# A change to a kernel

A Trainium2 kernel in raw Bass. Each change is traced through the code before it is run; then its result is given, and at the end why.

## The inputs

From the reference program:

~~~python
kernel_name = 'mk_gnn_ffn_d1_gnn_r8_0d09bc'
_drawn_inputs = setup_inputs
def setup_inputs(seed: int=0):
    np.random.seed(seed)
    _w = jnp.asarray
    def _rec_inputs():
        import jax
        import jax.numpy as jnp
        _gk = jax.random.key(seed)
        x = -0.000125 + 0.9999 * jax.random.normal(jax.random.fold_in(_gk, 1), (8192, 512), jnp.float32)
        src = jax.random.randint(jax.random.fold_in(_gk, 2), (131072,), 0, 8192, jnp.int32)
        dst = jax.random.randint(jax.random.fold_in(_gk, 3), (131072,), 0, 8192, jnp.int32)
        _o = jnp.argsort(dst, stable=True)
        src = src[_o]
        dst = dst[_o]
        edge_weight = jax.random.uniform(jax.random.fold_in(_gk, 12), (131072,), jnp.float32, 0.0, 0.999998)
        return (x, src, dst, edge_weight)
    x, src, dst, edge_weight = _rec_inputs()
    def _L0_gnn_setup():
        import jax, jax.numpy as jnp
        import numpy as np
        N_NODES = 8192
        N_EDGES = 65536
        FEAT_DIM = 512
        EMBED_DIM = 512
        key = jax.random.key(seed)
        k1, k2, k3, k4, k5 = jax.random.split(key, 5)
        x = jax.random.normal(k1, (N_NODES, FEAT_DIM), dtype=jnp.float32)
        limit = float(np.sqrt(6.0 / (EMBED_DIM + FEAT_DIM)))
        weight = jax.random.uniform(k2, (EMBED_DIM, FEAT_DIM), dtype=jnp.float32, minval=-limit, maxval=limit)
        row = jax.random.randint(k3, (N_EDGES,), 0, N_NODES, dtype=jnp.int64)
        col = jax.random.randint(k4, (N_EDGES,), 0, N_NODES, dtype=jnp.int64)
        vals = jax.random.uniform(k5, (N_EDGES,), dtype=jnp.float32)
        return {'x': x, 'weight': weight, 'row': row, 'col': col, 'vals': vals}
    _L0_gnn_all = _L0_gnn_setup()
    _L0_gnn_in = {k: v for k, v in _L0_gnn_all.items() if k in ('weight',)}
    del _L0_gnn_all
    def _L0_ffn_setup():
        import jax, jax.numpy as jnp
        import numpy as np
        MARK_AX = 0
        OP_MUL = 1
        OPCODE_BASE = 2
        ALU_LO, ALU_HI = (64, 80)
        AX_CARRY_LO, AX_CARRY_HI = (96, 112)
        OUTPUT_LO, OUTPUT_HI = (128, 144)
        NIB_A, NIB_B, RESULT, OP_START = (0, 1, 2, 3)
        GE_DIM = 160
        N_POS = 8
        N_LAYERS = 7
        OPCODE = 27
        def _decode_nibble(x16):
            return jnp.argmax(x16 > 0.5, axis=-1).astype(x16.dtype)
        key = jax.random.key(seed)
        k1, k2, k3 = jax.random.split(key, 3)
        x_bd = jax.random.uniform(k1, (4, 1024, 512), dtype=jnp.float32)
        W = jax.random.normal(k2, (N_LAYERS, GE_DIM, GE_DIM), dtype=jnp.float32) * 0.05
        b = jax.random.normal(k3, (N_LAYERS, GE_DIM), dtype=jnp.float32) * 0.01
        return {'x_bd': x_bd, 'W': W, 'b': b}
    _L0_ffn_all = _L0_ffn_setup()
    _L0_ffn_in = {k: v for k, v in _L0_ffn_all.items() if k in ('W', 'b')}
    del _L0_ffn_all
    return {'x': x, 'src': src, 'dst': dst, 'edge_weight': edge_weight, 'L0_gnn_weight': _L0_gnn_in['weight'], 'L0_ffn_W': _L0_ffn_in['W'], 'L0_ffn_b': _L0_ffn_in['b']}
def setup_inputs(seed=0):
    import zlib
    import numpy as np
    out = dict(_drawn_inputs(seed))
    spreads = {}
    factors = {}
    for name, (base, spread) in spreads.items():
        noise = np.random.default_rng([zlib.crc32(name.encode()), seed]).standard_normal(out[name].shape)
        drawn = base * np.exp(spread * noise) if base else spread * noise
        out[name] = jnp.asarray(drawn.astype(out[name].dtype))
    for name, factor in factors.items():
        out[name] = (out[name] * factor).astype(out[name].dtype)
    return out
~~~

## The kernel

This version passes the check below. Parts that the changes do not touch are left out, as marked.

~~~python
from contextlib import ExitStack
from itertools import chain, islice
import concourse.bass as bass
from concourse import mybir
F32 = mybir.dt.float32
I32 = mybir.dt.int32
I16 = mybir.dt.int16
BF16 = mybir.dt.bfloat16
ALU = mybir.AluOpType
ACT = mybir.ActivationFunctionType
AX_X = mybir.AxisListType.X
def gnn_ffn(nc, x, src, dst, edge_weight, gnn_w, ffn_w, ffn_b, out):
    P = 128
    N, D = x.shape
    E = src.shape[0]
    T = N // P
    KD = D // P
    PARTS = 4
    NC = E // (P * PARTS)
    NS = NC + T - 1
    NSP = NC + T
    AHEAD = 8
    MORE = 2 * AHEAD
    CH = PARTS * NC
    KEY = 13
    QB = (NC * P).bit_length() - 1
    RING = 8
    SR = 8
    AGG = 4
    BEHIND = 2
    TURN_SLOTS = 6
    FFN_AT = 16
    LOADS = 16
    LT = T // LOADS
    LAST_STEPS = 12
    L, G = ffn_w.shape[0], ffn_w.shape[1]
    GH = G // 2
    GP = 96
    LH = L - 2
    NT = 4
    QUARTERS = 4
    QT = T // QUARTERS
    SLOTS = QT * P
    GROUPS = QT // NT
    NH = 8
    FIRST_PACK = 2
    GS = 216
    PASSES = -(-SLOTS // GS)
    MARK_AX, OP_MUL, OPVAL = 0, 1, 2 + 27
    IN_A, IN_B, IN_OP, RESULT = 0, 1, 3 + 27, 2
    NIB0, OUT0 = 64, 128
    EPS = 1e-5
    MAGIC = float(3 << 22)
    assert N == 1 << KEY and 1 << QB == NC * P and NC + T < D and T == 64 and 32 * PARTS <= P
    def sort_slots():
        yield "pack", 0, 0
        for k in range(1, QB + 1):
            if k > 7:
                yield "turn", k, 0
                for _ in range(TURN_SLOTS):
                    yield "rest", k, 0
                yield "turned", k, 0
            yield "flip", k, 0
            for j in reversed(range(min(k, 7) if k <= 7 else 7, k) if k > 7 else range(k)):
                yield "keys", k, j
                yield "weights", k, j
            if 7 < k < QB:
                yield "turn", k, 1
                for _ in range(TURN_SLOTS):
                    yield "rest", k, 1
                yield "turned", k, 1
                for j in reversed(range(7)):
                    yield "keys", k, j
                    yield "weights", k, j
        yield "index", 0, 0
        yield "source", 0, 0
        for what in ("maxima", "counts", "rows"):
            yield what + " summed", 0, 0
            for _ in range(TURN_SLOTS):
                yield "rest", 0, 0
            yield what, 0, 0
    TURNS = 2 * (QB - 7) - 1
    SORT_SLOTS = list(sort_slots())
    ON_TENSOR = ("turn", "maxima summed", "counts summed", "rows summed")
    assert sum(what == "turn" for what, _, _ in SORT_SLOTS) == TURNS
    def plan():
        vector_times = {"pack": 6.0, "flip": 0.3, "keys": 0.6, "weights": 0.85, "turned": 1.9, "maxima": 2.5,
                        "counts": 2.0, "rows": 2.0, "index": 0.4, "source": 0.8}
        turn, tile, start = 0.9, 3.75, 24.0
        vector, tensor, n, behind, inverts, b = 3.0, start, 0, [], [], 0
        end = start + T * tile + turn * (TURNS + 3)
        head, is_open = 0, False
        for g in range(2):
            for at, (what, _, _) in enumerate(SORT_SLOTS):
                if g and vector > end - 12.0 and not is_open:
                    head = at
                    break
                if what in ON_TENSOR:
                    while n < T - 1 and tensor + tile / 2 < vector:
                        tensor, n = tensor + tile, n + 1
                    behind.append((n, g, what))
                    vector = tensor = max(vector, tensor)
                    vector, tensor = vector + turn, tensor + turn
                    is_open = True
                elif what != "rest":
                    is_open = False
                vector += vector_times.get(what, 0.0)
                inverts.append(0)
                while b < LOADS and (vector > start + (b * LT + 1) * tile or what in ON_TENSOR and b <= n // LT):
                    inverts[-1], b = inverts[-1] + 1, b + 1
        inverts[-1] += LOADS - b
        return behind, inverts, head
    BEHIND_TILE, INVERTS, HEAD = plan()
    HEAD_TURNS = sum(what == "turn" for what, _, _ in SORT_SLOTS[:HEAD])
    def slots_with_steps(g):
        left = SORT_SLOTS[HEAD if g == 0 else 0:] if g + 1 < PARTS else []
        share = {"keys": 1.0, "weights": 1.0, "turned": 1.2, "flip": 0.4, "rest": 0.5}
        room = (NS - LAST_STEPS) / max(1.0, sum(share.get(what, 0.7) for what, _, _ in left))
        found, at = [0] * NS, 0.0
        for what, _, _ in left:
            found[int(at * room)] += 1
            at += share.get(what, 0.7)
        return found
    ctx = ExitStack()
    with ctx:
        def sb(name, shape, dt=F32):
            return ctx.enter_context(nc.sbuf_tensor(name, shape, dt))
        def sem(name):
            return ctx.enter_context(nc.semaphore(name))
        h_dram = nc.dram_tensor("h_rows", [N, D], F32, kind="Internal").ap()
        x1 = sb("x1", [P, T, D])
        EARLY = 2 * LH * 2 * GP + 4 * GP + 4 * 2 * GS
        AT_S = RING * D
        AT_EARLY = AT_S + SR * P
        AT_IOTA = AT_EARLY + EARLY
        AT_DATA = AT_IOTA + N // 2
        AT_SORT = AT_DATA + PARTS * 3 * NC
        AT_TAB = AT_SORT + 3 * NC + NC // 2
        REGION = AT_TAB + NSP + NC + T
        region = sb("region", [P, REGION])
        def carver(start, end):
            at = [start]
            def carve(n, dt=F32):
                at[0] += n
                assert at[0] <= end, (at[0], end)
                v = region[:, at[0] - n:at[0]]
                return v if dt == F32 else v.bitcast(dt)
            return carve
        carve = carver(0, AT_IOTA)
        w_load = carve(KD * D).rearrange("p (k f) -> p k f", k=KD)
        wT = carve(KD * D).rearrange("p (k f) -> p k f", k=KD)
        xT = carve(2 * D).rearrange("p (s k n) -> p s k n", s=2, k=KD)
        h_out = carve(4 * D).rearrange("p (s f) -> p s f", s=4)
        junk = carve(D).bitcast(BF16).rearrange("p (s f) -> p s f", s=2)
        gathered = region[:, 0:AT_S].rearrange("p (s f) -> p s f", s=RING)
        spread = region[:, AT_S:AT_EARLY].rearrange("p (s n) -> p s n", s=SR)
        carve = carver(AT_EARLY, AT_IOTA)
        all_fwT = carve(2 * LH * 2 * GP)[0:GP, :]
        fwT = all_fwT.rearrange("p (h l e) -> p h l e", h=2, l=LH)
        all_fw_in = carve(4 * GP)[0:GP, :]
        fw_in = all_fw_in.rearrange("p (s e) -> p s e", s=2)
        act_f = carve(4 * 2 * GS)[0:GP, :].rearrange("p (b h n) -> p b h n", b=2, h=2)
        fw_load = act_f.rearrange("p b h n -> p (b h n)")[0:GH, 0:2 * LH * G].rearrange("p (h l d) -> p h l d", h=2, l=LH)
        iota_n = region[:, AT_IOTA:AT_DATA].bitcast(I16)
        carve = carver(AT_DATA, AT_SORT)
        dst_i = [carve(NC, I32) for _ in range(PARTS)]
        src_f = [carve(NC) for _ in range(PARTS)]
        weight = [carve(NC) for _ in range(PARTS)]
        carve = carver(AT_SORT, AT_TAB)
        keys = [carve(NC), carve(NC)]
        rest = carve(NC + NC // 2)
        swaps = [rest[:, i * NC // 2:(i + 1) * NC // 2].bitcast(I32) for i in range(2)]
        low_kept = rest[:, NC:NC + NC // 2]
        below = low_kept
        over = rest[0:T, 0:NSP]
        carve = carver(AT_TAB, REGION)
        tile_of = carve(NSP).bitcast(I32)
        chunk_end = carve(NC).bitcast(I32)
        tile_end = carve(T).bitcast(I32)
        carve = carver(0, AT_EARLY)
        slot_hot = carve(QT * P).rearrange("p (t n) -> p t n", t=QT)
        nib = carve(QT * 64).rearrange("p (t j) -> p t j", t=QT)
        hot = carve(NH * 2 * 16).rearrange("p (t s j) -> p t s j", t=NH, s=2)
        f_twice = carve(NH)
        f_both = carve(NH)
        f_both_i = carve(3 * NH, I32).rearrange("p (s t) -> p s t", s=3)
        f_pair = carve(2 * NH).rearrange("p (t s) -> p t s", t=NH)
        picks = carve(3 * QT).rearrange("p (t c) -> p t c", t=QT)
        mark_axis = carve(QT).rearrange("p (t c) -> p t c", t=QT)
        f_top = carve(QT * 4).rearrange("p (t g) -> p t g", t=QT)
        f_val = carve(QT * 4).rearrange("p (t g) -> p t g", t=QT)
        marked = carve(T)
        place = carve(T)
        all_sd = carve(T)
        all_rstd = carve(T)
        all_mean = carve(T)
        gain = carve(T)
        shift = carve(T)
        f_in = carve(T * 5).rearrange("p (t c) -> p t c", t=T)
        junk_b = carve(D // 2).bitcast(BF16)
        carve = carver(AT_IOTA, AT_DATA)
        wide = max(SLOTS + P, PASSES * GS)
        both = carve(wide)
        packed = both[0:GP, :]
        f_res = both[GP:GP + 1, 0:4 * GS].rearrange("p (s n) -> p s n", s=2)
        answer = carve(wide // 2)[0:1, :].bitcast(BF16)
        upto = carve(QT + 1)[0:1, :]
        starts = carve(QUARTERS * (QT + 4), I32)[0:1, :].rearrange("p (h n) -> p h n", h=QUARTERS)
        alone = carve(QUARTERS, I32)[0:1, :]
        filled = carve(1)[0:1, :]
        active = carve(QUARTERS * PASSES, I32)[0:1, :].rearrange("p (h n) -> p h n", h=QUARTERS)
        zero_row = carve(QT)[0:1, :]
# ... lines 213 to 215 left out
        before = sb("before", [P, P])
# ... lines 217 to 238 left out
        psum = ctx.enter_context(nc.psum_tensor("psum", [P, 8 * D], F32))
        banks = psum[:, 0:AGG * D].rearrange("p (t f) -> p t f", t=AGG)
        def bank(i, n=1):
            return psum[:, i * D:(i + n) * D]
        XT_BANK, LOW_BANK, KEY_BANK, WEIGHT_BANK = 4, 4, 6, 7
# ... lines 244 to 264 left out
        s_tr, s_tev, s_mm, s_hev = sem("x_transposed"), sem("xT_ready"), sem("multiplied"), sem("h_evacuated")
        s_hst = [sem(f"h_stored{u}") for u in range(4)]
        s_gat = [sem(f"rows_gathered{k}") for k in range(RING)]
        s_landed = sem("chunks_landed")
        s_free = sem("slots_free")
        s_op = sem("spreads_ready")
# ... lines 271 to 300 left out
        def counters(eng, *names):
            found = [ctx.enter_context(eng.register(name)) for name in names]
            for register in found:
                eng.reg_mov(register, 0)
            return found
        def at_least(eng, semaphore, value):
            if not (isinstance(value, int) and value == 0):
                eng.wait_ge(semaphore, value)
        def ranges(g, i):
            first, last = max(0, i - NC + 1), min(T - 1, i)
            return ({"min_val": g * T + 1 + first, "max_val": g * T + 1 + last},
                    {"min_val": g * NC + 1 + i - last, "max_val": g * NC + 1 + i - first})
        def not_below_zero(eng, loaded, wanted):
            for of, to in zip(loaded, wanted):
                eng.reg_alu(to, of, 0, ALU.max)
        def row_of(g):
            return slice(32 * g, 32 * g + 1)
        SORT_STEPS = {"pack": 2, "flip": 1, "keys": 3, "weights": 3}
        def progress(turn):
            steps = turns = buffer = 0
            for what, _, _ in SORT_SLOTS:
                if what == "turn":
                    if turns == turn:
                        break
                    turns += 1
                steps += SORT_STEPS.get(what, 0)
                buffer ^= what == "weights"
            return steps, buffer
        def normalise(eng, h):
            t = slice(h * QT, (h + 1) * QT)
            def wide(a, n):
                return a[:, t].unsqueeze(2).to_broadcast([P, QT, n])
            eng.tensor_tensor(nib, x1[:, t, NIB0:NIB0 + 64], wide(all_mean, 64), ALU.subtract)
            eng.tensor_tensor(picks[:, :, 0:2], x1[:, t, MARK_AX:MARK_AX + 2], wide(all_mean, 2), ALU.subtract)
            eng.tensor_tensor(picks[:, :, 2:3], x1[:, t, OPVAL:OPVAL + 1], wide(all_mean, 1), ALU.subtract
                              ).then_inc(s_norm, 1)
            eng.wait_ge(s_norm, 2 * h + 1)
            eng.tensor_tensor(picks, picks, wide(all_rstd, 3), ALU.mult)
            eng.tensor_tensor(nib, nib, wide(all_rstd, 64), ALU.mult).then_inc(s_norm, 1)
        @block.sync
        def _(sp):
            def load_edges(g):
                for to, given, done_by in zip((src_f[g].bitcast(I32), dst_i[g], weight[g]), (src, dst, edge_weight), s_edge[g]):
                    sp.dma_start(to, given.rearrange("(g p t) -> g p t", g=PARTS, p=P)[g]).then_inc(done_by, 16)
            def load_x(i):
                n = T // LOADS
                sp.dma_start(x1[:, i * n:(i + 1) * n, :],
                             x[i * n * P:(i + 1) * n * P, :].rearrange("(t p) f -> p t f", p=P)).then_inc(s_x[i], 16)
# ... lines 349 to 354 left out
            for n in range(T):
                sp.wait_ge(s_hev, n + 1)
                sp.dma_start(h_dram[n * P:(n + 1) * P, :], h_out[:, n % 4, :]).then_inc(s_hst[n % 4], 16)
            def load_ffn():
                sp.wait_ge(s_fz, 4)
# ... lines 360 to 375 left out
            def landed(c):
                sp.wait_ge(s_gat[c % RING], 16 * (c // RING + 1))
                sp.sem_inc(s_landed, 1)
            def free(c):
                g, i = divmod(c, NC)
                if i == 0:
                    sp.wait_ge(s_tab, g + 1)
                if i % MORE == 0:
                    sp.reg_load(ends, chunk_end[row_of(g), i:i + MORE])
                not_below_zero(sp, ends[i % MORE:i % MORE + 1], ended)
                sp.wait_ge(s_done, ended[0])
                sp.sem_inc(s_free, 1)
# ... lines 388 to 395 left out
            def store_hots(h):
                for k in range(h * (QT // NH), (h + 1) * (QT // NH)):
                    t = slice(k * NH, (k + 1) * NH)
                    sp.wait_ge(s_hot, k + 1)
                    sp.dma_start(out_v[:, t, 0:late], x1[:, t, 0:late]).then_inc(s_out, 16)
# ... lines 401 to 409 left out
        def _(pool):
# ... lines 411 to 423 left out
            for u in range(4):
                pool.wait_ge(s_hst[u], 16 * (T // 4))
            for c in range(CH):
                g, i = divmod(c, NC)
                if c >= RING:
                    pool.wait_ge(s_free, c - RING + 1)
                if i == 0:
                    pool.wait_ge(s_index, g + 1)
                pool.indirect_dma_start(
                    gathered[:, (c + 1) % RING, :], None, h_dram,
                    bass.IndirectOffsetOnAxis(ap=dst_i[g][:, i:i + 1], axis=0),
                ).then_inc(s_gat[c % RING], 16)
            for h in range(QUARTERS):
                pool.wait_ge(s_mark, h + 1)
# ... lines 438 to 443 left out
        def _(act):
# ... lines 445 to 447 left out
            def row_sum(a, func, bias, into):
                if sums[0] > 1:
                    act.wait_ge(s_sum, sums[0] - 1)
                act.activation(junk[:, sums[0] % 2, :], a, func, bias=bias, accum_out=into).then_inc(s_sum, 1)
                sums[0] += 1
# ... lines 453 to 460 left out
            def x_sums(n):
                act.wait_ge(s_x[n // LT], 16)
                row_sum(x1[:, n, :], ACT.Copy, 0.0, x_sum[:, n:n + 1])
            def x_means(b):
                act.wait_ge(s_sum, sums[0])
                act.activation(x_neg[:, b * LT:(b + 1) * LT], x_sum[:, b * LT:(b + 1) * LT], ACT.Copy, scale=-1.0 / D
                               ).then_inc(s_mean, 1)
                act.wait_ge(s_mean, b + 1)
            def x_squares(n):
                row_sum(x1[:, n, :], ACT.Square, x_neg[:, n:n + 1], x_sq[:, n:n + 1])
            def x_deviations(b):
                act.wait_ge(s_sum, sums[0])
                act.activation(x_sd[:, b * LT:(b + 1) * LT], x_sq[:, b * LT:(b + 1) * LT], ACT.Sqrt, bias=eps[:, 0:1],
                               scale=1.0 / D).then_inc(s_sd, 1)
            def w_out(k):
                act.wait_ge(s_wtr, k + 1)
                act.activation(wT[:, k, :], bank(k), ACT.Copy).then_inc(s_wev, 1)
            def xT_out(n):
                act.wait_ge(s_tr, n + 1)
                if n >= 2:
                    act.wait_ge(s_mm, n - 1)
                act.activation(xT[:, n % 2, :, :].rearrange("p k n -> p (k n)"), bank(XT_BANK + n % 2), ACT.Copy
                               ).then_inc(s_tev, 1)
            def h_rows_out(n):
                act.wait_ge(s_mm, n + 1)
                if n % LT == 0:
                    act.wait_ge(s_rstd, n // LT + 1)
                if n >= 4:
                    act.wait_ge(s_hst[n % 4], 16 * (n // 4))
                act.activation(h_out[:, n % 4, :], bank(n % 4), ACT.Copy, scale=x_rstd[:, n:n + 1]).then_inc(s_hev, 1)
            turned_out = [0, 0]
            def turn_out(g):
                turn = turned_out[g]
                turned_out[g] += 1
                buffer = progress(turn)[1]
                act.wait_ge(s_turn_k[g], turn + 1)
                act.activation(keys[buffer], turned_keys, ACT.Copy).then_inc(s_key_in[g], 1)
                act.wait_ge(s_turn_w[g], turn + 1)
                act.activation(weight[g], turned_weights, ACT.Copy).then_inc(s_wgt_in[g], 1)
            def turns_out(n):
                for tile, g, what in BEHIND_TILE:
                    if tile == n and what == "turn":
                        turn_out(g)
            def statistics():
                for b in range(LOADS):
                    for n in range(b * LT, (b + 1) * LT):
                        x_sums(n)
                        yield
                    x_means(b)
                    yield
                    for n in range(b * LT, (b + 1) * LT):
                        x_squares(n)
                        yield
                    x_deviations(b)
                    yield
            known = statistics()
            def some_statistics(units):
                for _ in range(units):
                    next(known, None)
# ... lines 520 to 533 left out
            def seed(u):
                if u >= AGG:
                    act.wait_ge(s_agg, u - AGG + 1)
                act.activation(bank((u + 1) % AGG), x1[:, u % T, :], ACT.Copy).then_inc(s_seed, 1)
# ... lines 538 to 578 left out
            def pack_tiles(h, g):
                act.wait_ge(s_place, h + 1)
                act.reg_load(base, starts[0:1, h, g * NT:(g + 1) * NT])
                act.wait_ge(s_pk, h * GROUPS + g + 1)
                for i in range(NT):
                    b = act.snap(base[i], min_val=0, max_val=SLOTS)
                    at_least(act, s_pke, h * QT + g * NT + i)
                    act.activation(packed[0:5, bass.ds(b, P)], bank(5 + 2 * (g % 2))[0:5, i * P:(i + 1) * P], ACT.Copy
                                   ).then_inc(s_pke, 1)
            def layers_of_pass(between):
                for l in range(L - 1):
                    act.reg_add(layers, layers, 1)
                    for e in range(2):
                        act.wait_ge(s_fs[e], layers)
                        act.activation(act_f[:, l % 2, e, :], bank(2 * (l % 2) + e)[0:GP, 0:2 * GS], ACT.Relu,
                                       bias=bias[:, e, l:l + 1]).then_inc(s_fa[e], 1)
                    if l in between:
                        with act.If_ne(single, 0):
                            pack_tiles(*between[l])
            for g in range(GROUPS):
                pack_tiles(0, g)
            for h in range(QUARTERS):
                act.wait_ge(s_place, h + 1)
                act.reg_load(single, alone[0:1, h:h + 1])
                layers_of_pass({FIRST_PACK + g: (h + 1, g) for g in range(GROUPS)} if h + 1 < QUARTERS else {})
                act.reg_load(go, active[0:1, h, 1:2])
                with act.If_ne(go, 0):
                    with act.Fori(1, PASSES) as g:
                        act.reg_load(go, active[0:1, h, bass.ds(g, 1)])
                        with act.If_ne(go, 0):
                            layers_of_pass({})
                    if h + 1 < QUARTERS:
                        for g in range(GROUPS):
                            pack_tiles(h + 1, g)
        @block.vector
        def _(dve):
            steps = [0]
            def step(ins):
                steps[0] += 1
                ins.then_inc(s_v, 1)
                dve.wait_ge(s_v, steps[0])
            step(dve.memset(eps[:, :], EPS))
            dve.wait_ge(s_const, 2)
            dve.tensor_copy(part_f[:, :], part_i[:, :])
            step(dve.tensor_scalar(odd_i[:, :], part_i[:, :], 1, None, ALU.bitwise_and))
            step(dve.tensor_scalar(odd_sign[:, 1:2], odd_i[:, :], 2.0, -1.0, ALU.mult, ALU.add))
            step(dve.tensor_scalar(odd_sign[:, 0:1], odd_sign[:, 1:2], -1.0, None, ALU.mult))
            def sort_edges(g):
                done = turns = now = half = 0
                def pairs(a, j):
                    v = a.rearrange("p (b s d) -> p b s d", s=2, d=1 << (j if j < 7 else j - 7))
                    return v[:, :, 0, :], v[:, :, 1, :]
                def single(a, j):
                    return a.rearrange("p (b d) -> p b d", d=1 << (j if j < 7 else j - 7))
                for what, k, j in SORT_SLOTS:
                    if what == "pack":
                        dve.wait_ge(s_edge[g][0], 16)
                        dve.tensor_scalar(keys[1].bitcast(I32), src_f[g].bitcast(I32), KEY, 0x3C000000,
                                          ALU.logical_shift_left, ALU.bitwise_or).then_inc(s_sort[g], 1)
                        dve.wait_ge(s_edge[g][1], 16)
                        dve.wait_ge(s_sort[g], 1)
                        dve.tensor_tensor(keys[0].bitcast(I32), keys[1].bitcast(I32), dst_i[g], ALU.bitwise_or
                                          ).then_inc(s_sort[g], 1)
                        dve.wait_ge(s_edge[g][2], 16)
                        done += 2
                    elif what == "flip":
                        a = keys[now]
                        dve.wait_ge(s_sort[g], done)
                        if k == 1:
                            v = a.rearrange("p (b q) -> p b q", q=4)[:, :, 2:4]
                            dve.tensor_scalar(v, v, -1.0, None, ALU.mult).then_inc(s_sort[g], 1)
                        elif k < 7:
                            u = 1 << (k - 1)
                            v = a.rearrange("p (b q) -> p b q", q=4 * u)[:, :, u:3 * u]
                            dve.tensor_scalar(v, v, -1.0, None, ALU.mult).then_inc(s_sort[g], 1)
                        elif k == 7:
                            v = a.rearrange("p (b s q) -> p b s q", s=2, q=64)
                            dve.tensor_scalar(v[:, :, 0, :], v[:, :, 0, :], odd_sign[:, 0:1], None, ALU.mult)
                            dve.tensor_scalar(v[:, :, 1, :], v[:, :, 1, :], odd_sign[:, 1:2], None, ALU.mult
                                              ).then_inc(s_sort[g], 1)
                        else:
                            u = 1 << (k - 8)
                            v = a.rearrange("p (b q) -> p b q", q=min(4 * u, NC))[:, :, u:min(3 * u, NC)]
                            dve.tensor_scalar(v, v, -1.0, None, ALU.mult).then_inc(s_sort[g], 1)
                        done += 1
                        dve.wait_ge(s_sort[g], done)
                    elif what == "keys":
                        low, high = pairs(keys[now], j)
                        to_low, to_high = pairs(keys[1 - now], j)
                        low_w, high_w = pairs(weight[g], j)
                        swap = single(swaps[half], j)
                        kept = single(low_kept, j)
                        dve.wait_ge(s_sort[g], done - 1)
                        dve.tensor_tensor(swap, low, high, ALU.is_gt).then_inc(s_sort[g], 1)
                        if turns:
                            dve.wait_ge(s_wgt_in[g], turns)
                        dve.wait_ge(s_sort[g], done)
                        dve.tensor_copy(kept, low_w).then_inc(s_sort[g], 1)
                        dve.wait_ge(s_sort[g], done + 1)
                        dve.tensor_tensor(to_low, low, high, ALU.min).then_inc(s_sort[g], 1)
                        done += 3
                    elif what == "weights":
                        dve.wait_ge(s_sort[g], done - 1)
                        dve.copy_predicated(low_w, swap, high_w).then_inc(s_sort[g], 1)
                        dve.wait_ge(s_sort[g], done)
                        dve.tensor_tensor(to_high, low, high, ALU.max).then_inc(s_sort[g], 1)
                        dve.wait_ge(s_sort[g], done + 1)
                        dve.copy_predicated(high_w, swap, kept).then_inc(s_sort[g], 1)
                        done += 3
                        now = 1 - now
                        half = 1 - half
                    elif what == "turned":
                        turns += 1
                        if turns > (TURNS, HEAD_TURNS, 0, 0)[g]:
                            dve.wait_ge(s_turn_k[g], turns)
                            dve.tensor_copy(keys[now], turned_keys).then_inc(s_key_in[g], 1)
                            dve.wait_ge(s_turn_w[g], turns)
                            dve.tensor_copy(weight[g], turned_weights).then_inc(s_wgt_in[g], 1)
                        dve.wait_ge(s_key_in[g], turns)
                    elif what == "index":
                        dve.wait_ge(s_sort[g], done)
                        dve.tensor_scalar(dst_i[g], keys[now].bitcast(I32), N - 1, None, ALU.bitwise_and
                                          ).then_inc(s_index, 1)
                    elif what == "source":
                        src_i = keys[1 - now].bitcast(I32)
                        step(dve.tensor_scalar(src_i, keys[now].bitcast(I32), KEY, N - 1,
                                               ALU.logical_shift_right, ALU.bitwise_and))
                        dve.tensor_copy(src_f[g], src_i).then_inc(s_fin[g], 1)
                    elif what == "maxima":
                        dve.wait_ge(s_stair[g], 1)
                        step(dve.tensor_reduce(top_f[:, :], turned_keys.rearrange("p (b n) -> p b n", n=P), AX_X, ALU.max))
                        step(dve.tensor_scalar(top_i[:, :], top_f[:, :].bitcast(I32), KEY + 7, T - 1,
                                               ALU.logical_shift_right, ALU.bitwise_and))
                        step(dve.tensor_copy(top_f[:, :], top_i[:, :]))
                        dve.tensor_tensor(below.rearrange("p (b t) -> p b t", t=T),
                                          iota_p[:, 0:T].unsqueeze(1).to_broadcast([P, NC // P, T]),
                                          top_f[:, :].unsqueeze(2).to_broadcast([P, NC // P, T]), ALU.is_ge
                                          ).then_inc(s_fin[g], 1)
                    elif what == "counts":
                        dve.wait_ge(s_const, 7)
                        dve.wait_ge(s_stair[g], 2)
                        step(dve.tensor_scalar(m_col[:, :], counted[0:T, T:T + 1], float(NC - 1), None, ALU.min))
                        step(dve.tensor_tensor(last_col[:, :], m_col[:, :], part_f[0:T, :], ALU.add))
                        r = row_of(g)
                        dve.scalar_tensor_tensor(tile_end[r, :], counted[r, 0:T], float(NC - 1),
                                                 iota_n[r, g * NS + 1:g * NS + 1 + T], ALU.min, ALU.add)
                        dve.tensor_scalar(over, iota_n[0:T, 0:NSP], last_col[:, 0:1], None, ALU.is_gt)
                        dve.tensor_scalar(keys[1 - now][0:T, :], iota_n[0:T, 0:NC], m_col[:, 0:1], None, ALU.is_ge
                                          ).then_inc(s_fin[g], 1)
                    elif what == "rows":
                        dve.wait_ge(s_stair[g], 3)
                        r = row_of(g)
                        for cols, summed in ((slice(0, NC), turned_keys[r, :]), (slice(NC, NSP), counted[r, 0:T])):
                            dve.tensor_scalar(tile_of[r, cols], summed, float(g * T + 1), None, ALU.add)
                        dve.scalar_tensor_tensor(chunk_end[r, :], turned_weights[r, :], float(g * NS + 1),
                                                 iota_n[r, 0:NC], ALU.add, ALU.add).then_inc(s_tab, 1)
                        dve.wait_ge(s_tab, g + 1)
                    yield what
            inverted = [0]
            def invert(b):
                dve.wait_ge(s_sd, b + 1)
                dve.reciprocal(x_rstd[:, b * LT:(b + 1) * LT], x_sd[:, b * LT:(b + 1) * LT]).then_inc(s_rstd, 1)
                inverted[0] += 1
            second = sort_edges(1)
            for what, ready in zip(chain(sort_edges(0), islice(second, HEAD)), INVERTS):
                for _ in range(ready):
                    invert(inverted[0])
            walk = counters(dve, *[f"dve_tile{k}" for k in range(MORE)])
            minus_tile, of_step = counters(dve, "dve_minus_tile", "dve_chunk")
            def build(g, i):
                if i % MORE == 0:
                    dve.reg_load(walk, tile_of[row_of(g), i:i + MORE])
                of_tile, of_chunk = ranges(g, i)
                dve.reg_alu(minus_tile, walk[i % MORE], -1, ALU.mult)
                dve.reg_alu(of_step, minus_tile, g * T + 1 + g * NC + 1 + i, ALU.add)
                tile = dve.snap(walk[i % MORE], **of_tile)
                chunk = dve.snap(of_step, **of_chunk)
                slot = g * NS + i
                if slot >= SR:
                    dve.wait_ge(s_done, slot + 1 - SR)
                dve.scalar_tensor_tensor(spread[:, slot % SR, :], iota_n[:, bass.ds((tile - (g * T + 1)) * P, P)],
                                         src_f[g][:, bass.ds(chunk - (g * NC + 1), 1)],
                                         weight[g][:, bass.ds(chunk - (g * NC + 1), 1)].to_broadcast([P, P]),
                                         ALU.is_equal, ALU.mult).then_inc(s_op, 1)
            dve.wait_ge(s_mm, T)
            for g in range(PARTS):
                following = second if g == 0 else sort_edges(g + 1)
                for i, slots in enumerate(slots_with_steps(g)):
                    build(g, i)
                    for _ in range(slots):
                        next(following)
                    if g == 0 and i == SR:
                        for u in range(4):
                            dve.wait_ge(s_hst[u], 16 * (T // 4))
                        for cleared in (all_fwT, all_fw_in, bias.rearrange("p h l -> p (h l)"), fw_out[:, :]):
                            dve.memset(cleared, 0.0).then_inc(s_fz, 1)
            go, = counters(dve, "dve_live")
            dve.wait_ge(s_ev, 2 * T)
            for cleared in (packed, answer):
                dve.memset(cleared, 0.0)
            dve.memset(zero_row[:, :], 0.0)
            dve.memset(upto[:, :], 0.0).then_inc(s_rese, 1)
            dve.memset(ones_b[:, :], 1.0).then_inc(s_x1, 1)
            dve.wait_ge(s_x1, 1)
            seq = [0]
            def done(ins):
                seq[0] += 1
                ins.then_inc(s_seq, 1)
                dve.wait_ge(s_seq, seq[0])
            dve.wait_ge(s_alldev, 1)
            dve.tensor_scalar(all_mean[:, :], all_sum[:, :], 1.0 / D, None, ALU.mult)
            dve.reciprocal(all_rstd[:, :], all_sd[:, :]).then_inc(s_ev, 1)
            dve.wait_ge(s_ev, 2 * T + 1)
            dve.tensor_scalar(gain[:, :], all_rstd[:, :], 1.0, None, ALU.add).then_inc(s_gain, 1)
            dve.scalar_tensor_tensor(shift[:, :], all_mean[:, :], -1.0, all_rstd[:, :], ALU.mult, ALU.mult
                                     ).then_inc(s_gain, 1)
            dve.wait_ge(s_gain, 2)
            feature_steps, = counters(dve, "feature_steps_wanted")
            def again(ins):
                ins.then_inc(s_ln, 1)
                dve.reg_add(feature_steps, feature_steps, 1)
                dve.wait_ge(s_ln, feature_steps)
            def find_features(h):
                t = slice(h * QT, (h + 1) * QT)
                dve.wait_ge(s_norm, 2 * h + 2)
                dve.tensor_scalar(mark_axis, picks[:, :, 0:1], 0.5, None, ALU.is_ge)
                done(dve.scalar_tensor_tensor(nib, nib, 0.5, rev[:, :].unsqueeze(1).to_broadcast([P, QT, 64]),
                                              ALU.is_gt, ALU.mult))
                dve.scalar_tensor_tensor(marked[:, t].unsqueeze(2), picks[:, :, 1:2], 0.5, mark_axis, ALU.is_ge, ALU.mult)
                dve.tensor_copy(f_in[:, t, 4:5], picks[:, :, 2:3])
                done(dve.tensor_reduce(f_top, nib.rearrange("p t (g j) -> p t g j", g=4), AX_X, ALU.max))
                done(dve.tensor_scalar(f_val, f_top, -1.0, 16.0, ALU.mult, ALU.add))
                dve.scalar_tensor_tensor(f_in[:, t, 0:4], f_top, 0.0, f_val, ALU.is_gt, ALU.mult).then_inc(s_mark, 1)
                dve.wait_ge(s_mark, h + 1)
            def place_quarter(h):
                t = slice(h * QT, (h + 1) * QT)
                dve.wait_ge(s_rank2, h + 1)
                done(dve.scalar_tensor_tensor(place[:, t], bank(7)[:, 0:QT], 1.0, marked[:, t], ALU.add, ALU.mult))
                done(dve.tensor_scalar(place[:, t], place[:, t], -1.0, None, ALU.add))
                done(dve.tensor_tensor_scan(upto[:, 1:QT + 1], bank(7)[0:1, QT:2 * QT], zero_row[:, :], 0.0, ALU.add, ALU.add))
                done(dve.tensor_copy(starts[:, h, 0:QT + 1], upto[:, :]))
                done(dve.tensor_scalar(filled[:, :], upto[:, QT:QT + 1], 1.0 / GS, None, ALU.mult))
                dve.tensor_scalar(alone[:, h:h + 1], filled[:, :], 1.0, None, ALU.is_le)
                dve.tensor_scalar(active[:, h, :], iota_p[0:1, 0:PASSES], filled[:, 0:1], None, ALU.is_lt
                                  ).then_inc(s_place, 1)
                dve.wait_ge(s_place, h + 1)
            def slot_hots(h):
                at_least(dve, s_pk, h * GROUPS)
                for g in range(GROUPS):
                    t = slice(h * QT + g * NT, h * QT + (g + 1) * NT)
                    dve.tensor_tensor(slot_hot[:, g * NT:(g + 1) * NT, :],
                                      iota_p[:, :].unsqueeze(1).to_broadcast([P, NT, P]),
                                      place[:, t].unsqueeze(2).to_broadcast([P, NT, P]), ALU.is_equal
                                      ).then_inc(s_hotf, 1)
            pass_no, = counters(dve, "results_wanted")
            def answers(h):
                def one_pass(slots):
                    dve.reg_add(pass_no, pass_no, 1)
                    dve.wait_ge(s_res, pass_no)
                    again(dve.tensor_scalar(f_res[:, 0, :], bank(4)[0:1, 0:2 * GS], b_out[:, 0:1], MAGIC, ALU.add, ALU.add))
                    again(dve.tensor_scalar(f_res[:, 1, :], f_res[:, 0, :], MAGIC, 0.0, ALU.subtract, ALU.max))
                    again(dve.tensor_scalar(f_res[:, 0, :], f_res[:, 1, :], 15.0, None, ALU.min))
                    again(dve.scalar_tensor_tensor(answer[:, slots], f_res[:, 0, GS:2 * GS], 16.0,
                                                   f_res[:, 0, 0:GS], ALU.mult, ALU.add))
                    dve.memset(f_res[:, 1, 0:1], 0.0).then_inc(s_rese, 1)
                one_pass(slice(0, GS))
                dve.reg_load(go, active[0:1, h, 1:2])
                with dve.If_ne(go, 0):
                    with dve.Fori(1, PASSES) as g:
                        dve.reg_load(go, active[0:1, h, bass.ds(g, 1)])
                        with dve.If_ne(go, 0):
                            one_pass(bass.ds(g * GS, GS))
                dve.memset(f_res[:, 1, 1:2], 0.0).then_inc(s_quarter, 1)
            def add_hots(h):
                for half in range(QT // NH):
                    k = h * (QT // NH) + half
                    t = slice(k * NH, (k + 1) * NH)
                    for g in range(NH // NT):
                        dve.wait_ge(s_sp, k * (NH // NT) + g + 1)
                        for i in range(NT):
                            n = k * NH + g * NT + i
                            last = dve.scalar_tensor_tensor(junk_b[:, i * P:(i + 1) * P], iota_p[:, :], place[:, n:n + 1],
                                                            bank(6)[:, i * P:(i + 1) * P], ALU.is_equal, ALU.mult,
                                                            accum_out=f_both[:, g * NT + i:g * NT + i + 1])
                        last.then_inc(s_spe, 1)
                    dve.wait_ge(s_spe, (k + 1) * (NH // NT))
                    done(dve.tensor_copy(f_both_i[:, 0, :], f_both[:, :]))
                    dve.tensor_scalar(f_both_i[:, 1, :], f_both_i[:, 0, :], 15, None, ALU.bitwise_and)
                    dve.tensor_scalar(f_twice[:, :], marked[:, t], 2.0, None, ALU.mult)
                    done(dve.tensor_scalar(f_both_i[:, 2, :], f_both_i[:, 0, :], 4, None, ALU.arith_shift_right))
                    done(dve.tensor_copy(f_pair.rearrange("p t s -> p s t"), f_both_i[:, 1:3, :]))
                    done(dve.tensor_tensor(hot.rearrange("p t s j -> p (t s) j"),
                                           iota_p[:, 0:16].unsqueeze(1).to_broadcast([P, 2 * NH, 16]),
                                           f_pair.rearrange("p t s -> p (t s)").unsqueeze(2).to_broadcast([P, 2 * NH, 16]),
                                           ALU.is_equal))
                    done(dve.tensor_tensor(hot.rearrange("p t s j -> p t (s j)"), hot.rearrange("p t s j -> p t (s j)"),
                                           f_twice[:, :].unsqueeze(2).to_broadcast([P, NH, 32]), ALU.mult))
                    dve.wait_ge(s_y, (k + 1) * NH)
                    dve.tensor_tensor(x1[:, t, OUT0:OUT0 + 32], x1[:, t, OUT0:OUT0 + 32],
                                      hot.rearrange("p t s j -> p t (s j)"), ALU.add).then_inc(s_hot, 1)
                    dve.wait_ge(s_hot, k + 1)
            normalise(dve, 0)
            find_features(0)
            place_quarter(0)
            slot_hots(0)
            find_features(1)
            for h in range(QUARTERS):
                if h + 1 < QUARTERS:
                    place_quarter(h + 1)
                    slot_hots(h + 1)
                if h:
                    add_hots(h - 1)
                if h + 2 < QUARTERS:
                    find_features(h + 2)
                answers(h)
            add_hots(QUARTERS - 1)
        @block.tensor
        def _(pe):
            pe.wait_ge(s_const, 4)
            pe.wait_ge(s_wc, KD)
            for k in range(KD):
                for j in range(KD):
                    last = pe.transpose(bank(k)[:, j * P:(j + 1) * P], w_load[:, j, k * P:(k + 1) * P], ident[:, :])
                last.then_inc(s_wtr, 1)
            def turn_x(n):
                if n % LT == 0:
                    pe.wait_ge(s_x[n // LT], 16)
                if n >= 2:
                    pe.wait_ge(s_tev, n - 1)
                for k in range(KD):
                    last = pe.transpose(bank(XT_BANK + n % 2)[:, k * P:(k + 1) * P], x1[:, n, k * P:(k + 1) * P], ident[:, :])
                last.then_inc(s_tr, 1)
            def multiply(n):
                pe.wait_ge(s_tev, n + 1)
                if n < 4:
                    pe.wait_ge(s_wev, KD)
                else:
                    pe.wait_ge(s_hev, n - 3)
                for k in range(KD):
                    last = pe.matmul(bank(n % 4), xT[:, n % 2, k, :], wT[:, k, :], start=(k == 0), stop=(k == KD - 1))
                last.then_inc(s_mm, 1)
            def turn_edges(g, turn):
                steps, buffer = progress(turn)
                pe.wait_ge(s_sort[g], steps - 1)
                if turn or g:
                    pe.wait_ge(s_key_in[g if turn else g - 1], turn if turn else TURNS)
                for b in range(NC // P):
                    last = pe.transpose(bank(KEY_BANK)[:, b * P:(b + 1) * P], keys[buffer][:, b * P:(b + 1) * P], ident[:, :])
                last.then_inc(s_turn_k[g], 1)
                pe.wait_ge(s_sort[g], steps)
                if turn or g:
                    pe.wait_ge(s_wgt_in[g if turn else g - 1], turn if turn else TURNS)
                for b in range(NC // P):
                    last = pe.transpose(bank(WEIGHT_BANK)[:, b * P:(b + 1) * P], weight[g][:, b * P:(b + 1) * P], ident[:, :])
                last.then_inc(s_turn_w[g], 1)
            def turn_maxima(g):
                steps, buffer = progress(TURNS)
                pe.wait_ge(s_sort[g], steps)
                for b in range(NC // P):
                    last = pe.transpose(bank(KEY_BANK)[:, b * P:(b + 1) * P], keys[buffer][:, b * P:(b + 1) * P], ident[:, :])
                last.then_inc(s_stair[g], 1)
            def sum_counts(g):
                pe.wait_ge(s_fin[g], 2)
                blocks = NC // P
                for b in range(blocks):
                    pe.matmul(counted[:, 0:T], ones[:, :], below[:, b * T:(b + 1) * T],
                              start=(b == 0), stop=(b == blocks - 1))
                for b in range(blocks):
                    last = pe.matmul(counted[0:T, T:T + 1], below[:, b * T:(b + 1) * T], ones[:, 0:1],
                                     start=(b == 0), stop=(b == blocks - 1))
                last.then_inc(s_stair[g], 1)
            def sum_rows(g):
                buffer = progress(TURNS)[1]
                pe.wait_ge(s_fin[g], 3)
                pe.matmul(turned_keys, ones[0:T, :], over[:, 0:NC], start=True, stop=True)
                pe.matmul(counted[:, 0:T], ones[0:T, :], over[:, NC:NSP], start=True, stop=True)
                pe.matmul(turned_weights, ones[0:T - 1, :], keys[1 - buffer][0:T - 1, :],
                          start=True, stop=True).then_inc(s_stair[g], 1)
            turned = [0] * PARTS
            def of_sort(g, what):
                if what == "turn":
                    turn_edges(g, turned[g])
                    turned[g] += 1
                elif what == "maxima summed":
                    turn_maxima(g)
                elif what == "counts summed":
                    sum_counts(g)
                elif what == "rows summed":
                    sum_rows(g)
# ... lines 968 to 978 left out
            def add_step(g, i):
# ... lines 980 to 992 left out
                pe.matmul(banks[:, bass.ds(pe.snap(tile_wanted) % AGG, 1), :].rearrange("p t f -> p (t f)"),
                          spread[:, slot % SR, :],
                          gathered[:, bass.ds(pe.snap(chunk_wanted) % RING, 1), :].rearrange("p s f -> p (s f)"),
                          start=False, stop=True, skip_group_check=True).then_inc(s_done, 1)
            for g in range(PARTS):
# ... lines 998 to 1017 left out
            def rank_quarter(h):
                t = slice(h * QT, (h + 1) * QT)
                pe.wait_ge(s_mark, h + 1)
                if h:
                    pe.wait_ge(s_place, h)
                pe.matmul(bank(7)[:, 0:QT], before[:, :], marked[:, t], start=True, stop=True)
                pe.matmul(bank(7)[:, QT:2 * QT], ones[:, :], marked[:, t], start=True, stop=True).then_inc(s_rank2, 1)
            def pack_tiles(h, g):
                k = h * GROUPS + g
                pe.wait_ge(s_hotf, k + 1)
                if k >= 2:
                    pe.wait_ge(s_pke, (k - 1) * NT)
                for i in range(NT):
                    last = pe.matmul(bank(5 + 2 * (g % 2))[0:5, i * P:(i + 1) * P], f_in[:, k * NT + i, :],
                                     slot_hot[:, g * NT + i, :], start=True, stop=True)
                last.then_inc(s_pk, 1)
            def spread_tiles(h, g):
                pe.wait_ge(s_quarter, h + 1)
                pe.reg_load(base, starts[0:1, h, g * NT:(g + 1) * NT])
                at_least(pe, s_spe, h * GROUPS + g)
                for i in range(NT):
                    b = pe.snap(base[i], min_val=0, max_val=SLOTS)
                    last = pe.matmul(bank(6)[:, i * P:(i + 1) * P], ones_b[:, :], answer[:, bass.ds(b, P)],
                                     start=True, stop=True)
                last.then_inc(s_sp, 1)
# ... lines 1043 to 1077 left out
                def between(l):
                    if l == 0 and h + 1 < QUARTERS:
                        rank_quarter(h + 1)
                    if h and 0 <= l - FIRST_PACK < GROUPS:
                        spread_tiles(h - 1, l - FIRST_PACK)
                    if h + 1 < QUARTERS and 0 <= l - FIRST_PACK < GROUPS:
                        with pe.If_ne(single, 0):
                            pack_tiles(h + 1, l - FIRST_PACK)
# ... lines 1086 to 1097 left out
_INS = ["x", "src", "dst", "edge_weight", "L0_gnn_weight", "L0_ffn_W", "L0_ffn_b"]
def kernel(**inputs):
# ... lines 1100 to 1105 left out
    for name in _INS:
        a = _np.ascontiguousarray(inputs[name])
        arrays[f"in_{name}"] = a
        args.append(nc.dram_tensor(f"in_{name}", a.shape, _mybir.dt.from_np(a.dtype), kind="ExternalInput").ap())
    args.append(nc.dram_tensor("out_0", inputs["x"].shape, _mybir.dt.float32, kind="ExternalOutput").ap())
# ... lines 1111 to 1114 left out
~~~

## The check

Each version is built for the chip and then run in the instruction-level simulator with its race detector on. The run must end, and the outputs must be finite and agree with the reference within bounds. A version can fail by a data race, a semaphore race, a deadlock, NaN or inf, wrong values, a read of memory that it has not written, or a refusal by the build. The simulator fills memory that was never written with NaN and refuses most reads of bytes that still belong to an earlier tile.

## Change 1, to the kernel above

~~~diff
--- before.py
+++ after.py
@@ -24,7 +24,7 @@
     CH = PARTS * NC
     KEY = 13
     QB = (NC * P).bit_length() - 1
-    RING = 8
+    RING = 11
     SR = 8
     AGG = 4
     BEHIND = 2
~~~

### Trace

1. The diff has one hunk: `RING = 8` becomes 11.
   - Directly touched: the `s_gat` list, the `c % RING` and `(c + 1) % RING` indices, and the `s_free` threshold.
   - Through `AT_S = RING * D`: the starts of `spread`, the early FFN weights, `iota_n`, the edge data, sort buffers and tables, plus `REGION`. The first carver, `carver(0, AT_IOTA)`, still packs from 0.

2. Slot protocol. The gather for chunk c writes slot `(c + 1) % RING` and posts on `s_gat[c % RING]`.
   - c=0 uses slot 1, c=10 slot 0, c=11 slot 1 again, and c=1023 slot 1 (1024 = 93·11 + 1).
   - `landed` waits for `16 * (c // RING + 1)`: 16 at c=0, 32 at c=11, 1504 at c=1023 on `s_gat[0]`. Each matches its own semaphore's count.
   - Reuse: c=11 waits `s_free` >= 1, which is chunk 0 freed.
   - `ranges` gives chunk numbers starting at `g * NC + 1`, and PE reads `pe.snap(chunk_wanted) % RING`, so chunk 0 is read at slot 1. Writer and reader agree. `add_step` is partly left out, and the page text does not say how a register modulo 11 is lowered; nothing rests on it here.

3. Space. D=512, NC=256, T=64, NSP=320.
   - EARLY = 1920 + 384 + 1728 = 4032 words.
   - AT_S = 5632, AT_EARLY = 6656, AT_IOTA = 10688, AT_DATA = 14784, AT_SORT = 17856, AT_TAB = 18752, REGION = 19392 words = 77568 bytes.
   - `x1` is 64·512·4 = 131072 bytes. Together they take 208640.
   - The Trainium skill (SBUF) gives about 208 KiB usable, which leaves about 4,200. `before` takes 512. The remaining declarations (constants, statistics columns) are mostly left out, so the total cannot be closed. A build refusal stays possible but is not shown.

4. What do the moved early buffers now share? The first carver fixes, in words:
   - `w_load` 0–2048, `wT` 2048–4096, `xT` 4096–5120.
   - `h_out` 5120–7168, in four slots starting at 5120, 5632, 6144 and 6656.
   - `junk` 7168–7680.

   With RING=8, `gathered` was 0–4096 and `spread` 4096–5120, exactly over `xT`. With RING=11, `gathered` is 0–5632 (over `w_load`, `wT`, `xT` and `h_out` slot 0), and `spread` is 5632–6656, exactly over `h_out` slots 1 and 2.

5. Is the wider `gathered` ordered behind `xT` and `h_out` slot 0? Pool runs `pool.wait_ge(s_hst[u], 16 * (T // 4))` for all four u before the first gather. That is 256 on each, so all 64 stores have finished reading `h_out`. Each store follows `s_hev`, which follows `s_mm`, so the last reads of `xT` and `wT` are behind it too. This closes.

6. Is the moved `spread` ordered behind `h_out` slots 1 and 2? The first writes come from `build(0, 0)`, after `dve.wait_ge(s_mm, T)`.
   - In `build`, the wait `s_done >= slot + 1 - SR` starts only at slot 8, so steps 0 to 7 add no wait.
   - `s_mm` = 64 means the matmuls are finished. That covers `xT`, but not `h_out`.
   - The last tiles in slots 1 and 2 are n=61 and n=62. ACT writes them in `h_rows_out` after `s_mm` >= 62 and 63, then increments `s_hev`. The SP stores read them after `s_hev` >= 62 and 63.
   - PE's `multiply(63)` waits `s_hev` >= 60, so `s_mm` = 64 carries only n <= 59 evacuated.

7. Does some other VectorE wait cover n=61 and 62? The sort of part 0 waits on `s_key_in`, `s_wgt_in` and `s_stair`. None is an `s_hev` or `s_hst` count, and PE's last multiply can come after them. The wait `dve.wait_ge(s_hst[u], 16 * (T // 4))` stands under `g == 0 and i == SR`, after `build(0, 8)`; it guards the memsets only. So `build(0, 0)` writes words 5632–5760 while ACT may write `h_out[:, 1, :]` for n=61 at 5632–6144, and while the store DMA reads it. Steps 4 to 7 meet slot 2 and n=62 likewise. No semaphore orders these pairs.

8. The other moved buffers.
   - `all_fwT` starts at 6656 and covers `h_out` slot 3 and `junk`. Its memset comes after the `s_hst` waits of step 7, and `h_rows_out` depends through `s_rstd` on the statistics that used `junk`, so it closes.
   - `act_f` and `fw_load` start at 8960, past `junk`.
   - The late carver, `carver(0, AT_EARLY)`, only has a larger limit.

9. Weighing. The unordered VectorE write of `spread` over `h_out` slots 1 and 2, against ACT's writes and the store reads, lacks an ordering on every schedule, so the race detector should report it. Damaged rows of h are its possible consequence and rank below it. A refusal for space would come earlier but rests on unseen declarations. The forecast is a data race.

Verdict before the run: it fails with a data race (chance of passing: 4 in 100).

### Result

The version failed with a data race.

~~~text
RaceCondition: Single-core race (core 0)
WRITE(region) without proper synchronization with prior op READ(region) that updates h_stored1 to 256, but this WRITE only waited on h_stored1 >= 240. The prior op is SDMA packets on HWDGE queue of SP (qSPDynamicHW) engines 0,1,2,3,4,5,6,7,8,9,10,11,12,13,14,15 (#90 on engine 0).
Prior Instruction I-204 :  SP DMACopy wait:S[h_evacuated]>=62 out=[dt.float32@h_rows_set+3997696:[[512, 128], [1, 512]]] in=[dt.float32@region_set+5632:[[19392, 128], [1, 512]]] queue=qSPDynamicHW mode=Copy oob_is_err=True cce_op=AluOpType.bypass single_packet=False ant_dge_precooked=True  update:S[h_stored1]+=16
Current Instruction I-15859 : DVE TensorScalarPtr out=[dt.float32@region_set+5632:[[19392, 128], [1, 128]]] in=[dt.int16@region_set+21376:[[38784, 128], [1, 128]], dt.float32@region_set+15808:[[19392, 128], [1, 1]], dt.float32@region_set+16832:[[19392, 128], [0, 128]]] op0=AluOpType.is_equal reverse0=False op1=AluOpType.mult reverse1=False apply_transpose=False is_tensor_scalar_addr=False is_scalar_tensor_tensor=True is_tensor_tensor_scan=False negate_second_output=False  update:S[spreads_ready]++1
~~~

## Trying a fix

Steps 6 and 7 found this fault: the SP store of tile 61 reads region word 5632 and raises h_stored1 to 256, while the DVE write in build(0, 0) has only 240 behind it. The four s_hst waits must precede that build.

~~~diff
--- before.py
+++ after.py
@@ -762,4 +762,6 @@
                                          ALU.is_equal, ALU.mult).then_inc(s_op, 1)
             dve.wait_ge(s_mm, T)
+            for u in range(4):
+                dve.wait_ge(s_hst[u], 16 * (T // 4))
             for g in range(PARTS):
                 following = second if g == 0 else sort_edges(g + 1)
@@ -769,6 +771,4 @@
                         next(following)
                     if g == 0 and i == SR:
-                        for u in range(4):
-                            dve.wait_ge(s_hst[u], 16 * (T // 4))
                         for cleared in (all_fwT, all_fw_in, bias.rearrange("p h l -> p (h l)"), fw_out[:, :]):
                             dve.memset(cleared, 0.0).then_inc(s_fz, 1)
~~~

All 64 stores, and the evacuations before them, finish before any spread write; the memsets stay behind the same waits. A cycle is unlikely: Pool already needs these counts before its first gather, and the head of the sort and all inversions precede the moved waits. The space total evidently fits, since the run reached the simulator. The remaining risk is a second fault in left-out lines or in the register modulo 11. Chance of passing: 77 in 100.

The patched version passed the check.

The run confirms that the moved waits close the race and that no second fault shows in the simulator; the patched version was not run on a chip. It cures the fault and keeps `RING = 11`. "The four s_hst waits must precede that build" asks too much: `spread` covers `h_out` slots 1 and 2, so `s_hst[1]` and `s_hst[2]` would do there. Builds 0 to 7 can no longer overlap the last stores.

## Why change 1 failed

The rule comes from the code and the message: an engine's write must follow the completion of the store that reads those bytes.

With 8 slots, `spread` was words 4096 to 5120, exactly `xT`, whose last reader is the matmul that `s_mm` reports. That protected the same lines.

The Trainium skill (DMA) makes the full completion count the proof that a transfer is finished, so nothing orders the pair on a chip either. Wrong rows in `h_dram` are possible there.

The trace in hindsight. Steps 6 and 7 decided it: the store that reads `h_out` slot 1 is in the reported pair.

One claim goes too far. Step 7's "No semaphore orders these pairs" includes ACT's write of tile 61. The message credits the build with `h_stored1` >= 240 = 16 * 15, in the printed lines the wait of `h_rows_out(61)`; after tile 59 alone it would be 224. So ACT had probably got past that write, by a route in left-out order; step 6's "carries only n <= 59 evacuated" is likely too low. Step 9 repeats the claim when it counts ACT's writes among the unordered pairs. Only the store pair is shown.

The row length 19392 in the message agrees with step 3's `REGION`. The build accepted the size, closing step 3. The patched version settles the modulo 11 question for the simulator.

To carry over. When a ring length also sets the offset of an overlaid buffer, recompute which earlier buffer each moved range now covers. Then check that the wait before its first write covers that buffer's last uses, here the read by a store rather than by a matmul.
